# A change to a kernel

A Trainium2 kernel in Tile for eight cores. Each change is traced through the code before it is run; then its result is given, and at the end why.

## The inputs

From the reference program:

~~~python
kernel_name = 'mk_prb_d1_jaxref_r8_58dbd1'
~~~

The reference program's inputs, by name, type and shape, before any split over the cores:

~~~text
L0_attn_x: bfloat16 [16, 512, 128]
L0_attn_ln_g: bfloat16 [128]
L0_attn_ln_b: bfloat16 [128]
L0_attn_Wq: bfloat16 [128, 128]
L0_attn_bq: bfloat16 [128]
L0_attn_Wk: bfloat16 [128, 128]
L0_attn_bk: bfloat16 [128]
L0_attn_Wv: bfloat16 [128, 128]
L0_attn_bv: bfloat16 [128]
L0_ffn_router_w: bfloat16 [8, 128]
L0_ffn_expert_bias: bfloat16 [8]
L0_ffn_w1: bfloat16 [8, 256, 128]
L0_ffn_w3: bfloat16 [8, 256, 128]
L0_ffn_w2: bfloat16 [8, 128, 256]
L0_ffn_sw1: bfloat16 [2, 256, 128]
L0_ffn_sw3: bfloat16 [2, 256, 128]
L0_ffn_sw2: bfloat16 [2, 128, 256]
~~~

## The kernel

This version passes the check below. Parts that the changes do not touch are left out, as marked.

~~~python
import ml_dtypes
import numpy as np
from concourse import mybir
import concourse.bass as bass
F32 = mybir.dt.float32
BF = mybir.dt.bfloat16
I32 = mybir.dt.int32
U32 = mybir.dt.uint32
AF = mybir.ActivationFunctionType
ALU = mybir.AluOpType
AX = mybir.AxisListType
EPS = 1e-5
SHIFT = 60.0
SAFE_BOUND = 132.0
NT = 23
def input_shard_spec():
    return {"L0_attn_x": (("core_a", "core_b", "hbm"), None, None)}
def _consts():
    p = np.arange(128)
    ident = np.eye(128)
    blockones = (p[:, None] // 8 == np.arange(16)[None, :]).astype(np.float64)
    sel = np.zeros((128, 64))
# ... lines 23 to 25 left out
    before = (p[:, None] < p[None, :]).astype(np.float64)
    row = np.tile(p[None, :].astype(np.float64), (128, 1))
# ... lines 28 to 37 left out
    iota = np.tile(np.arange(8, dtype=np.float32)[None, :], (128, 1))
    e = np.arange(8)
    before8 = np.tile((e[None, :] < e[:, None]).astype(np.float32).reshape(1, 64), (128, 1))
    iota24 = np.tile(np.arange(24, dtype=np.float32)[None, :], (128, 1))
# ... lines 42 to 45 left out
def kernel(tc, ins, outs):
# ... lines 47 to 52 left out
    xn_d = nc.dram_tensor("xn_dram", [1024, 128], BF)
    y_d = nc.dram_tensor("y_dram", [128 * NT, 128], F32)
    with tc.sbuf_pool(name="sb", bufs=1) as sb, tc.sbuf_pool(name="work", bufs=2) as wk, tc.sbuf_pool(
        name="pp", bufs=15
    ) as pp, tc.sbuf_pool(name="wp", bufs=4) as wpool, tc.sbuf_pool(name="gp", bufs=3) as gp, tc.psum_pool(name="psS", bufs=3) as psS, tc.psum_pool(name="psB", bufs=1) as psB:
        x_sb = sb.tile([128, 2, 4, 128], BF, name="x_sb")
        for b in range(2):
            nc.sync.dma_start(out=x_sb[:, b], in_=x[b].rearrange("(p j) d -> p j d", p=128))
        bfc = sb.tile([128, 976], BF, name="bfc")
        nc.scalar.dma_start(out=bfc[:, 0:208], in_=bfc_d[:, 0:208])
        fc = sb.tile([128, 237], F32, name="fc")
        ident, blk, sel = bfc[:, 0:128], bfc[:, 128:144], bfc[:, 144:208]
        before, row128 = bfc[:, 208:336], bfc[:, 336:464]
# ... lines 66 to 69 left out
        w1s = sb.tile([128, 4, 128], BF, name="w1s")
        w3s = sb.tile([128, 4, 128], BF, name="w3s")
        w2s = sb.tile([128, 2, 2, 128], BF, name="w2s")
        wcat = sb.tile([128, 3, 16, 128], BF, name="wcat")
        xg = sb.tile([128, 24, 128], BF, name="xg")
        w2r = xg[:, 0:16].rearrange("p (a e) d -> p a e d", a=2)
        wts = {}
        xrT = sb.tile([128, 2, 512], BF, name="xrT")
        wqkv = sb.tile([128, 3, 128], BF, name="wqkv")
        def tload(dst, src):
            nc.sync.dma_start(out=dst, in_=src, transpose=True)
        tload(w1s[:].rearrange("p t h -> p (t h)"), ins["L0_ffn_sw1"].rearrange("e h d -> (e h) d"))
        for i, n in enumerate(("L0_attn_Wq", "L0_attn_Wk", "L0_attn_Wv")):
            nc.sync.dma_start(out=wqkv[:, i], in_=ins[n][:, :])
        tload(xrT[:].rearrange("p b t -> p (b t)"), x.rearrange("b t d -> (b t) d"))
        nc.sync.dma_start(out=fc[:], in_=fc_d[:, :])
        nc.sync.dma_start(out=bfc[:, 208:464], in_=bfc_d[:, 208:464])
        def late_loads():
            tload(wcat[:, 0].rearrange("p t h -> p (t h)"), ins["L0_ffn_w1"].rearrange("e h d -> (e h) d"))
            tload(wcat[:, 1].rearrange("p t h -> p (t h)"), ins["L0_ffn_w3"].rearrange("e h d -> (e h) d"))
            tload(w2r.rearrange("p a e d -> p a (e d)"), ins["L0_ffn_w2"].rearrange("e d h -> (e d) h"))
            for a in range(2):
                nc.sync.dma_start(out=wcat[:, 2].rearrange("p (e a) d -> p a e d", a=2)[:, a], in_=w2r[:, a])
            nc.sync.dma_start(out=bfc[:, 464:976], in_=bfc_d[:, 464:976])
        def small_loads():
            tload(w3s[:].rearrange("p t h -> p (t h)"), ins["L0_ffn_sw3"].rearrange("e h d -> (e h) d"))
            tload(w2s[:].rearrange("p a e d -> p a (e d)"), ins["L0_ffn_sw2"].rearrange("e d h -> (e d) h"))
        vecs = sb.tile([128, 3], BF, name="vecs")
        for i, n in enumerate(("L0_attn_ln_g", "L0_attn_ln_b", "L0_attn_bq")):
            nc.gpsimd.dma_start(out=vecs[:, i : i + 1], in_=ins[n][:].rearrange("(p o) -> p o", o=1))
        bv = sb.tile([128, 128], BF, name="bv")
        nc.gpsimd.dma_start(
            out=bv[:], in_=ins["L0_attn_bv"][:].rearrange("(o p) -> o p", o=1).to_broadcast([128, 128])
        )
        rw_n = sb.tile([8, 128], BF, name="rw_n")
        nc.gpsimd.dma_start(out=rw_n[:], in_=ins["L0_ffn_router_w"][:, :])
        eb = sb.tile([128, 8], BF, name="eb")
        nc.gpsimd.dma_start(
            out=eb[:], in_=ins["L0_ffn_expert_bias"][:].rearrange("(o p) -> o p", o=1).to_broadcast([128, 8])
        )
        epsc = sb.tile([128, 1], F32, name="epsc")
        nc.vector.memset(epsc[:, 0:1], EPS)
        onesb = sb.tile([128, 128], BF, name="onesb")
        nc.vector.memset(onesb[:], 1.0)
        kg = sb.tile([128, 4, 2, 512], BF, name="kg")
        vp = sb.tile([128, 2, 4, 16, 32], BF, name="vp")
        def clear_v(b, eng):
            eng.memset(vp[:, b].rearrange("p k h c -> p (k h c)").bitcast(F32), 0.0)
            eng.memset(vp[:, b, :, :, 8:9], 1.0)
        clear_v(0, nc.vector)
        warm = sb.tile([128, 2], F32, name="warm")
        nc.scalar.activation(warm[:, 0:1], epsc[:, 0:1], AF.Sqrt)
        bc = lambda ap, sh: ap.to_broadcast(sh)
        mv = sb.tile([128, 2, 4, 2], F32, name="mv")
        rs = sb.tile([128, 2, 2, 4], F32, name="rs")
        xn = sb.tile([128, 2, 4, 128], BF, name="xn")
        xb = sb.tile([128, 2, 4, 128], BF, name="xb")
        xnT = sb.tile([128, 2, 512], BF, name="xnT")
        xaT = sb.tile([128, 2, 512], BF, name="xaT")
        sts = sb.tile([128, 2, 4, 6], F32, name="sts")
        def stat(b, j):
            nc.vector.bn_stats(sts[:, b, j], x_sb[:, b, j])
        def aggr(b, j):
            nc.vector.bn_aggr(mv[:, b, j], sts[:, b, j])
        ve = sb.tile([128, 2, 2, 4], F32, name="ve")
        mhalf = sb.tile([128, 8], F32, name="mhalf")
        nc.vector.memset(mhalf[:], -0.5)
        def var_eps(b, kind):
            if kind:
                nc.vector.tensor_scalar(ve[:, b, 1], mv[:, b, :, 1], 1.0 + EPS, EPS * EPS, ALU.mult, ALU.add)
            else:
                nc.vector.tensor_scalar(ve[:, b, 0], mv[:, b, :, 1], EPS, None, ALU.add)
        def rstd_pow(out_, in_):
            nc.gpsimd.tensor_tensor(out_, in_, mhalf[:, 0 : in_.shape[1]], ALU.pow)
        nmr = sb.tile([128, 2, 4], F32, name="nmr")
        def norm_rows(b, kind, js=range(4)):
            dst = (xn, xb)[kind]
            for j in js:
                rstd = rs[:, b, kind, j : j + 1]
                if b == 0:
                    nc.vector.tensor_scalar(
                        dst[:, b, j], x_sb[:, b, j], mv[:, b, j, 0:1], rstd, ALU.subtract, ALU.mult
                    )
                else:
                    nc.gpsimd.tensor_scalar(
                        dst[:, b, j], x_sb[:, b, j], rstd, nmr[:, kind, j : j + 1], ALU.mult, ALU.add
                    )
        tps = {}
        def norm_t(b, kind, tag):
            tp = tps[b, kind] = bank(tag, BF, "tp")
            for j in range(4):
                nc.tensor.transpose(tp[:, j * 128 : j * 128 + 128], (xn, xb)[kind][:, b, j], ident)
        def norm_evac(b, kind):
            if kind == 0:
                if b == 0:
                    nc.scalar.activation(xnT[:, b], tps[b, 0][:], AF.Copy)
                else:
                    nc.vector.tensor_copy(xnT[:, b], tps[b, 0][:])
            else:
                nc.vector.tensor_scalar(xaT[:, b], tps[b, 1][:], vecs[:, 0:1], vecs[:, 1:2], ALU.mult, ALU.add)
        def bank(tag, dtype=F32, name="bk"):
            return (psS if tag == "S" else psB).tile([128, 512], dtype, name=name, tag=tag)
        scr = sb.tile([128, 2048], BF, name="scr")
        ggs = sb.tile([128, 2, 4, 512], BF, name="ggs")
        def gate(dst, hp, w):
            th = scr[:].bitcast(F32).rearrange("p (a t) -> p a t", a=2)
            nc.scalar.activation(th[:, :, 0:w], hp[:, :, 0:w], AF.Tanh, scale=0.5)
            nc.vector.scalar_tensor_tensor(dst, th[:, :, 0:w], 1.0, hp[:, :, 0:w], ALU.add, ALU.mult)
        def shared_h1(b, pair):
            hp = psS.tile([128, 2, 512], F32, name="hp", tag="S")
            u = 2 * pair
            for i in range(2):
                nc.tensor.matmul(hp[:, i], lhsT=w1s[:, u + i], rhs=xnT[:, b], start=True, stop=True)
            if b == 0:
                nc.scalar.activation(ggs[:, b, u : u + 2], hp[:], AF.Silu)
            else:
                gate(ggs[:, b, u : u + 2], hp, 512)
        def shared_h3(b, u, tag):
            h3 = bank(tag, name="h3")
            nc.tensor.matmul(h3[:], lhsT=w3s[:, u], rhs=xnT[:, b], start=True, stop=True)
            nc.vector.tensor_tensor(ggs[:, b, u], h3[:], ggs[:, b, u], ALU.mult)
        base = sb.tile([128, 2, 4, 128], F32, name="base")
        def shared_w2(b, tag, qts=range(4)):
            fp = bank(tag, name="fp")
            for qt in qts:
                for u in range(4):
                    nc.tensor.matmul(
                        fp[:, qt * 128 : qt * 128 + 128],
                        lhsT=ggs[:, b, u, qt * 128 : qt * 128 + 128],
                        rhs=w2s[:, u % 2, u // 2],
                        start=(u == 0),
                        stop=(u == 3),
                    )
            bv_ = base[:, b].rearrange("p q d -> p (q d)")
            xv = x_sb[:, b].rearrange("p q d -> p (q d)")
            if b == 0:
                nc.vector.tensor_tensor(bv_, fp[:], xv, ALU.add)
            else:
                nc.vector.scalar_tensor_tensor(bv_, fp[:], 0.5, xv, ALU.mult, ALU.add)
        idx = sb.tile([128, 24], U32, name="idx")
        s_u = sb.tile([128, 2, 8], U32, name="s_u")
        wch = sb.tile([128, 2, 8], F32, name="wch")
        ek = sb.tile([1, 24], I32, name="ek")
        xgT, ggr = {}, {}
        gg1 = sb.tile([128, 2, 512], BF, name="gg1")
        ysb = sb.tile([128, 512], F32, name="ysb")
        yg = wcat[:, 0:2].rearrange("p m u d -> p (m u d)").bitcast(F32).rearrange("p (t c d) -> p t c d", t=8, c=2)
        def tiles(g):
            return range(4 * g, min(4 * g + 4, NT))
        def dispatch(g):
            for k in tiles(g):
                nc.gpsimd.indirect_dma_start(
                    out=xg[:, k],
                    out_offset=None,
                    in_=xn_d[:, :],
                    in_offset=bass.IndirectOffsetOnAxis(ap=idx[:, k : k + 1], axis=0),
                )
        def fetch(g):
            wts[g] = wpool.tile([128, 4, 3, 2, 128], BF, name="wt")
            for i, k in enumerate(tiles(g)):
                v = nc.values_load(
                    ek[0:1, k : k + 1],
                    engines=[mybir.EngineType.SP],
                    min_val=0,
                    max_val=14,
                    skip_runtime_bounds_check_because="clamped to 7 and doubled when computed",
                )
                nc.sync.dma_start(out=wts[g][:, i], in_=wcat[:, :, bass.ds(v, 2)])
        def turn(g):
            n = len(tiles(g))
            xgT[g] = gp.tile([128, 4, 128], BF, name="xgT")
            nc.sync.dma_start(
                out=xgT[g][:, 0:n], in_=xg[:, 4 * g : 4 * g + n].rearrange("p a d -> p (a d)"), transpose=True
            )
        def routed_h1(g):
            hp = psS.tile([128, 2, 512], F32, name="hp", tag="S")
            w = 128 * len(tiles(g))
            for h in range(2):
                for i, k in enumerate(tiles(g)):
                    nc.tensor.matmul(
                        hp[:, h, 128 * i : 128 * i + 128],
                        lhsT=wts[g][:, i, 0, h],
                        rhs=xgT[g][:, i],
                        start=True,
                        stop=True,
                    )
            ggr[g] = gg1
            gate(ggr[g][:, :, 0:w], hp, w)
        def routed_h3(g, h, tag):
            h3 = bank(tag, name="h3")
            w = 128 * len(tiles(g))
            for i, k in enumerate(tiles(g)):
                nc.tensor.matmul(
                    h3[:, 128 * i : 128 * i + 128], lhsT=wts[g][:, i, 1, h], rhs=xgT[g][:, i], start=True, stop=True
                )
            nc.vector.tensor_tensor(ggr[g][:, h, 0:w], h3[:, 0:w], ggr[g][:, h, 0:w], ALU.mult)
        def routed_w2(g, tag):
            yp = bank(tag, name="y")
            n = len(tiles(g))
            for i, k in enumerate(tiles(g)):
                for h in range(2):
                    nc.tensor.matmul(
                        yp[:, 128 * i : 128 * i + 128],
                        lhsT=ggr[g][:, h, 128 * i : 128 * i + 128],
                        rhs=wts[g][:, i, 2, h],
                        start=(h == 0),
                        stop=(h == 1),
                    )
            nc.vector.tensor_copy(ysb[:, 0 : 128 * n], yp[:, 0 : 128 * n])
            nc.sync.dma_start(
                out=y_d[512 * g : 512 * g + 128 * n, :].rearrange("(a p) d -> p a d", p=128),
                in_=ysb[:, 0 : 128 * n].rearrange("p (a d) -> p a d", d=128),
            )
        def collect(t):
            for c in range(2):
                nc.gpsimd.indirect_dma_start(
                    out=yg[:, t, c],
                    out_offset=None,
                    in_=y_d[:, :],
                    in_offset=bass.IndirectOffsetOnAxis(ap=s_u[:, c, t : t + 1], axis=0),
                )
        def combine(t):
            for c in range(2):
                bt = base[:, t // 4, t % 4]
                nc.vector.scalar_tensor_tensor(bt, yg[:, t, c], wch[:, c, t : t + 1], bt, ALU.mult, ALU.add)
        qT = sb.tile([128, 2, 512], BF, name="qT")
        qx = sb.tile([128, 3, 2, 512], BF, name="qx")
        kT = sb.tile([128, 2, 512], BF, name="kT")
        kc = sb.tile([128, 2, 512], BF, name="kc")
        nkb = sb.tile([128, 2], F32, name="nkb")
        def QG(g, b, cols, r):
            return qT[r, b, cols] if g == 0 else qx[r, g - 1, b, cols]
        ps = {}
        bqs = sb.tile([128, 1], F32, name="bqs")
        def q_part(b, tag):
            pq = bank(tag, name="pq")
            nc.tensor.matmul(pq[:], lhsT=wqkv[:, 0], rhs=xaT[:, b], start=True, stop=True)
            ps["q", b] = pq
        def q_evac(b):
            if b == 0:
                nc.scalar.activation(qT[:, b], ps["q", b][:], AF.Identity, bias=bqs[:], scale=8.0**-0.5)
            else:
                nc.vector.tensor_scalar(qT[:, b], ps["q", b][:], vecs[:, 2:3], 8.0**-0.5, ALU.add, ALU.mult)
        def q_copies(b):
            nc.sync.dma_start(out=qx[:, :, b], in_=qT[:, b].unsqueeze(1).to_broadcast([128, 3, 512]))
        def k_part(b, tag):
            pk = bank(tag, name="pk")
            nc.tensor.matmul(pk[:], lhsT=wqkv[:, 1], rhs=xaT[:, b], start=True, stop=True)
            ps["k", b] = pk
        def k_evac(b):
            nc.vector.tensor_scalar(
                kT[:, b], ps["k", b][:], 1.0, 0.0, ALU.mult, ALU.add, accum_out=nkb[:, b : b + 1]
            )
            nc.vector.tensor_scalar(nkb[:, b : b + 1], nkb[:, b : b + 1], -1.0 / 512, None, ALU.mult)
        def k_centre(b):
            eng = nc.vector if b else nc.gpsimd
            eng.tensor_scalar(kc[:, b], kT[:, b], 1.0, nkb[:, b : b + 1], ALU.mult, ALU.add)
        def k_mask(b, gs):
            for g in gs:
                if b or g == 0:
                    nc.vector.tensor_scalar(
                        kg[:, g, b], kT[:, b], nkb[:, b : b + 1], kmask[:, g : g + 1], ALU.add, ALU.mult
                    )
                else:
                    nc.gpsimd.tensor_scalar(kg[:, g, b], kc[:, b], kmask[:, g : g + 1], 0.0, ALU.mult, ALU.add)
        def v_part(b, tag):
            pv = psB.tile([128, 4, 128], F32, name="pv", tag=tag)
            for kt in range(4):
                nc.tensor.matmul(
                    pv[:, kt], lhsT=xaT[:, b, kt * 128 : kt * 128 + 128], rhs=wqkv[:, 2], start=True, stop=True
                )
            ps["v", b] = pv
        def v_evac(b):
            nc.vector.tensor_tensor(
                vp[:, b, :, :, 0:8],
                ps["v", b][:].rearrange("p k (h d) -> p k h d", d=8),
                bc(bv[:].rearrange("p (h d) -> p h d", d=8).unsqueeze(1), [128, 4, 16, 8]),
                ALU.add,
            )
        rt = {}
        def router_a(tag):
            rp = bank(tag, BF, "rp")
            nc.tensor.transpose(rp[:, 0:8], rw_n[:], ident[0:8, 0:8])
            rt["rwT"] = sb.tile([128, 8], BF, name="rwT")
            nc.vector.tensor_copy(rt["rwT"][:], rp[:, 0:8])
        def router_mm(tag):
            rwT = rt["rwT"]
            lp = rt["lp"] = psB.tile([128, 9, 8], F32, name="lp", tag=tag)
            for t in range(8):
                lhs = xrT[:, t // 4].rearrange("d (p j) -> d j p", j=4)[:, t % 4]
                nc.tensor.matmul(lp[:, t], lhsT=lhs, rhs=rwT[:], start=True, stop=True)
            nc.tensor.matmul(lp[:, 8], lhsT=onesb[:], rhs=rwT[:], start=True, stop=True)
        def router_steps():
            lp = rt["lp"]
            S = [128, 8, 8]
            ls = sb.tile([128, 9, 8], F32, name="ls")
            nc.vector.tensor_copy(ls[:], lp[:])
            yield
            lg = sb.tile(S, F32, name="lg")
            t1 = sb.tile(S, F32, name="t1")
# ... lines 370 to 383 left out
            mx = sb.tile(S, F32, name="mx")
            ix = sb.tile(S, U32, name="ix")
# ... lines 386 to 388 left out
            df = rt["df"] = sb.tile([128, 8], F32, name="df")
# ... lines 390 to 393 left out
            oh = sb.tile([128, 2, 8, 8], F32, name="oh")
# ... lines 395 to 397 left out
            m = sb.tile([128, 64], BF, name="m")
            flat = lambda ap: ap.rearrange("p t e -> p (t e)")
            nc.vector.tensor_tensor(m[:], flat(oh[:, 0]), flat(oh[:, 1]), ALU.add)
            yield
            rk = bank(rt["tag"], name="rk")
            nc.tensor.matmul(rk[:, 64:72], lhsT=onesb[:], rhs=m[:, 0:8], start=True, stop=False, skip_group_check=True)
            for t in range(1, 8):
# ... lines 405 to 414 left out
            nq = sb.tile([128, 8], F32, name="nq")
            nc.vector.tensor_scalar(nq[:], rk[:, 64:72], 1.0 / 128, None, ALU.mult)
            yield
            c88 = sb.tile(S, F32, name="c88")
            nc.vector.tensor_tensor(c88[:], bc(iota8.unsqueeze(1), S), bc(nq[:].unsqueeze(2), S), ALU.is_lt)
            te = sb.tile([128, 8], F32, name="te")
# ... lines 421 to 424 left out
            tb = sb.tile([128, 8], F32, name="tb")
            nc.vector.tensor_reduce(tb[:], c88[:], op=ALU.add, axis=AX.X)
            yield
            sl = sb.tile(S, F32, name="sl")
# ... lines 429 to 436 left out
            sf = sb.tile([128, 16], F32, name="sf")
# ... lines 438 to 441 left out
            au = sb.tile([128, 16], U32, name="au")
            nc.vector.tensor_scalar(au[:], su, 7, None, ALU.logical_shift_right)
            af = sb.tile([128, 16], F32, name="af")
            nc.vector.tensor_copy(af[:], au[:])
            bf = sb.tile([128, 16], F32, name="bf")
            nc.vector.scalar_tensor_tensor(bf[:], af[:], -128.0, sf[:], ALU.mult, ALU.add)
            yield
            oa = sb.tile([128, 2, 8, 24], BF, name="oa")
            A = [128, 16, 24]
            oa3 = oa[:].rearrange("p c t a -> p (c t) a")
            nc.vector.tensor_tensor(oa3, bc(iota24.unsqueeze(1), A), bc(af[:].unsqueeze(2), A), ALU.is_equal)
            pa = sb.tile([128, 16, 2, 24], BF, name="pa")
# ... lines 454 to 458 left out
            yield
            ob = scr[:].rearrange("p (i b) -> p i b", b=128)
            for i in range(16):
                eng = nc.vector if i < 11 else nc.gpsimd
                eng.tensor_scalar(ob[:, i], row128, bf[:, i : i + 1], None, ALU.is_equal)
            yield
            ik = bank(rt["tag"], name="ik")
            for i in range(16):
                nc.tensor.matmul(
# ... lines 468 to 473 left out
            ee = sb.tile([1, 8], F32, name="ee")
            nc.vector.tensor_tensor(ee[:], tb[0:1], te[0:1], ALU.add)
            ce = sb.tile([1, 24, 8], F32, name="ce")
            E8 = [1, 24, 8]
            nc.vector.tensor_tensor(ce[:], bc(ee[:].unsqueeze(1), E8), bc(iota24[0:1].unsqueeze(2), E8), ALU.is_le)
            ef = sb.tile([1, 24], F32, name="ef")
            nc.vector.tensor_reduce(ef[:], ce[:], op=ALU.add, axis=AX.X)
            nc.vector.tensor_scalar(ek[:], ef[:], 7.0, 2.0, ALU.min, ALU.mult)
            ih = sb.tile([128, 24], F32, name="ih")
            nc.vector.tensor_scalar(ih[:], ik[:, 24:48], 128.0, None, ALU.mult)
            nc.vector.tensor_tensor(idx[:], ih[:], ik[:, 0:24], ALU.add)
            yield
        def router_th():
            th = rt["th"] = sb.tile([128, 8], F32, name="th")
            nc.scalar.activation(th[:], rt["df"][:], AF.Tanh, scale=0.5)
        def router_weights():
            th = rt["th"]
            nc.vector.tensor_scalar(wch[:, 0], th[:], 0.25, 0.25, ALU.mult, ALU.add)
            nc.vector.tensor_scalar(wch[:, 1], th[:], -0.25, 0.25, ALU.mult, ALU.add)
        yall = sb.tile([128, 2, 4, 4, 4, 8], F32, name="yall")
        flag = sb.tile([1, 2], I32, name="flag")
        sq = scr[:, 0:1024].rearrange("p (i t) -> p i t", i=2)
        bd = {}
        def squares(b):
            eng = nc.vector if b else nc.gpsimd
            eng.tensor_tensor(sq[:, 0], qT[:, b], qT[:, b], ALU.mult)
            eng.tensor_tensor(sq[:, 1], kc[:, b], kc[:, b], ALU.mult)
        def bound_mm(tag):
            np_ = bank(tag, name="np")[:, 0:128].rearrange("p (t i h) -> p t i h", t=4, i=2)
            for t in range(4):
                for i in range(2):
                    nc.tensor.matmul(
                        np_[:, t, i], lhsT=sq[:, i, t * 128 : t * 128 + 128], rhs=blk, start=True, stop=True
                    )
            bd["np"] = np_
        def bound_a():
            bd["nm"] = wk.tile([128, 32], F32, name="nm")
            nc.vector.tensor_reduce(bd["nm"][:], bd["np"].rearrange("p t i h -> p (i h) t"), op=ALU.max, axis=AX.X)
        def bound_b(tag):
            tp = bank(tag, name="nmT")[0:32, 0:128]
            nc.tensor.transpose(tp, bd["nm"][:], identf)
            bd["cm"] = wk.tile([32, 1], F32, name="cm32")
            nc.vector.tensor_reduce(bd["cm"][:], tp, op=ALU.max, axis=AX.X)
        def bound_c(tag, b):
            rp = bank(tag, name="rowp")[0:1, 0:32]
            nc.tensor.matmul(rp, lhsT=bd["cm"][:], rhs=identf[0:32, 0:32], start=True, stop=True)
            row = wk.tile([1, 32], F32, name="row")
            nc.vector.tensor_copy(row[:], rp)
            nc.vector.tensor_tensor(row[:, 0:16], row[:, 0:16], row[:, 16:32], ALU.mult)
            bm = wk.tile([1, 1], F32, name="bm")
            nc.vector.tensor_reduce(bm[:], row[:, 0:16], op=ALU.max, axis=AX.X)
            nc.vector.tensor_scalar(flag[:, b : b + 1], bm[:], SAFE_BOUND * SAFE_BOUND, None, ALU.is_le)
        cmx = sb.tile([128, 4, 16], F32, name="cmx")
        cmb = sb.tile([128, 4, 16], BF, name="cmb")
        cmt = sb.tile([16, 4, 128], BF, name="cmt")
        def true_max(b):
            for h in range(16):
                j, g = h // 4, h % 4
                r = slice(32 * j, 32 * j + 32)
                for qp in range(2):
                    s2 = psS.tile([128, 2, 512], F32, name="s2", tag="S")
                    for i in range(2):
                        q0 = (2 * qp + i) * 128
                        nc.tensor.matmul(
                            s2[:, i], lhsT=QG(g, b, slice(q0, q0 + 128), r), rhs=kg[r, g, b], start=True, stop=True
                        )
                    nc.vector.tensor_reduce(cmx[:, 2 * qp : 2 * qp + 2, h], s2[:], op=ALU.max, axis=AX.X)
            nc.vector.tensor_scalar(cmb[:], cmx[:], -1.0, SHIFT, ALU.mult, ALU.add)
            cp = psB.tile([16, 4, 128], BF, name="cmp", tag="m0")
            for qt in range(4):
                nc.tensor.transpose(cp[:, qt], cmb[:, qt], ident)
            nc.vector.tensor_copy(cmt[:], cp[:])
            for g in range(4):
                nc.vector.tensor_scalar(kg[:, g, b], kg[:, g, b], spare[:, g : g + 1], None, ALU.add)
                pl = psB.tile([128, 512], F32, name="pl", tag="m1")
                nc.tensor.matmul(
                    pl[:], lhsT=place[0:16, g], rhs=cmt[:].rearrange("h q t -> h (q t)"), start=True, stop=True
                )
                qd = qT[:, b] if g == 0 else qx[:, g - 1, b]
                nc.vector.scalar_tensor_tensor(qd, qd, kept[:, g : g + 1], pl[:], ALU.mult, ALU.add)
        outt = sb.tile([128, 2, 4, 4, 4, 8], BF, name="outt")
        ptiles, avt = {}, {}
        groups = [(b, qh, g) for b in range(2) for qh in range(2) for g in range(4)]
        def halves(G, kp):
            i = G - 12
            return i // 2, 2 * (i % 2) + kp
        def scores_half(G, kp, split):
            qp, g = halves(G, kp)
            ss = [psS.tile([128, 2, 4, 2, 64], F32, name="s", tag="S") for _ in range(2)]
            for jps in ((1,), (0,)) if split else ((0, 1),):
                for kt in range(4):
# ... lines 565 to 576 left out
                for jp in jps:
                    p = ptiles[G, kp, jp] = pp.tile([128, 2, 4, 128], BF, name="p")
                    nc.scalar.activation(p[:], ss[jp][:].rearrange("k j t q p -> k j t (q p)"), AF.Exp, bias=-SHIFT)
        def scores(G, kp, split=False, redo=False):
            b, qh, g = groups[G]
            if G >= 12:
                scores_half(G, kp, split)
                return
            ss = [psS.tile([128, 2, 2, 256], F32, name="s", tag="S") for _ in range(2)]
            for jps in ((1,), (0,)) if split else ((0, 1),):
                for k2 in range(2):
                    kt = 2 * kp + k2
                    for jp in jps:
                        for j in (2 * jp, 2 * jp + 1):
                            r = slice(32 * j, 32 * j + 32)
                            nc.tensor.matmul(
                                ss[j // 2][:, j % 2, k2],
                                lhsT=kg[r, g, b, kt * 128 : kt * 128 + 128],
                                rhs=QG(g, b, slice(qh * 256, qh * 256 + 256), r),
                                start=True,
                                stop=True,
                            )
                for jp in jps:
                    if not redo:
                        ptiles[G, kp, jp] = pp.tile([128, 2, 2, 256], BF, name="p")
                    nc.scalar.activation(ptiles[G, kp, jp][:], ss[jp][:], AF.Exp, bias=-SHIFT)
        def weighted(G, kp, jps=(0, 1)):
            b, qh, g = groups[G]
            if kp == 0 and 0 in jps:
                avt[G] = psB.tile([128, 512], F32, name="av", tag="m0")
            av = avt[G]
            if G >= 12:
                g = halves(G, kp)[1]
                for kt in range(4):
                    for jp in jps:
                        for i in range(2):
                            j = 2 * jp + i
                            nc.tensor.matmul(
                                av[32 * j : 32 * j + 32, 128 * kp : 128 * kp + 128],
                                lhsT=vp[:, 1, kt, 4 * j + g],
                                rhs=ptiles[G, kp, jp][:, i, kt],
                                start=(kt == 0),
                                stop=(kt == 3),
                                skip_group_check=True,
                            )
                return
            for k2 in range(2):
                kt = 2 * kp + k2
                for jp in jps:
                    for i in range(2):
                        j = 2 * jp + i
                        nc.tensor.matmul(
                            av[32 * j : 32 * j + 32, 0:256],
                            lhsT=vp[:, b, kt, 4 * j + g],
                            rhs=ptiles[G, kp, jp][:, i, k2],
                            start=(kt == 0),
                            stop=(kt == 3),
                            skip_group_check=True,
                        )
        avss = {}
        def av_evac(G, cols=slice(0, 256)):
            avss[G] = wk.tile([128, 256], BF, name="avs")
            nc.vector.tensor_copy(avss[G][:, cols], avt[G][:, cols])
        def finish_half(G, tag, kps=(0, 1)):
            qp, g = halves(G, kps[0])
            n = len(kps)
            r = slice(64 * qp, 64 * qp + 64)
            ypb = psB.tile([128, 512], F32, name="yp", tag=tag)
            yp = ypb[r, 0 : 128 * n].rearrange("p (k q c) -> p k q c", k=n, q=2)
            for i, kp in enumerate(kps):
                for q in range(2):
                    c = 128 * kp + 64 * q
                    nc.tensor.matmul(yp[:, i, q], lhsT=avss[G][:, c : c + 64], rhs=sel, start=True, stop=True)
            normalize(ypb, r, g, n)
        def normalize(ypb, r, g, n, between=None):
            yp = ypb[r, 0 : 128 * n].rearrange("p (k j c) -> p k j c", k=n, c=16)
            rc = wk.tile([128, 2, 8], F32, name="rch")
            nc.vector.reciprocal(rc[r, 0:n], yp[:, :, :, 8])
            if between:
                between()
            nc.vector.tensor_tensor(
                yall[r, 1, 2:4].rearrange("p q j g d -> p g (q j) d")[:, g : g + n],
                yp[:, :, :, 0:8],
                bc(rc[r, 0:n].unsqueeze(3), [r.stop - r.start, n, 8, 8]),
                ALU.mult,
            )
        def weighted_direct(ypb, kp, jp):
            for q in range(2):
                for j in (2 * jp, 2 * jp + 1):
                    c = 64 * q + 16 * j
                    for kt in range(4):
                        nc.tensor.matmul(
                            ypb[64:128, c : c + 16],
                            lhsT=ptiles[15, kp, jp][:, j % 2, kt, 64 * q : 64 * q + 64],
                            rhs=vp[:, 1, kt, 4 * j + 2 + kp, 0:16],
                            start=(kt == 0),
                            stop=(kt == 3),
                        )
        def finish(G, tag="m1"):
            if G >= 12:
                finish_half(G, tag)
                return
            b, qh, g = groups[G]
            avs = avss.pop(G)
            ypb = psB.tile([128, 512], F32, name="yp", tag=tag)
            yp = ypb[:, 0:128].rearrange("p (q j c) -> p q j c", q=2, j=4)
            for q in range(2):
                nc.tensor.matmul(
                    yp[:, q].rearrange("p j c -> p (j c)"),
                    lhsT=avs[:, q * 128 : q * 128 + 128],
                    rhs=sel,
                    start=True,
                    stop=True,
                )
            rc = wk.tile([128, 2, 4], F32, name="rc")
            nc.vector.reciprocal(rc[:], yp[:, :, :, 8])
            qs = slice(2 * qh, 2 * qh + 2)
            nc.vector.tensor_tensor(
                yall[:, b, qs, :, g], yp[:, :, :, 0:8], bc(rc[:].unsqueeze(3), [128, 2, 4, 8]), ALU.mult
            )
        def last_add(qp, g0, g1):
            r = slice(64 * qp, 64 * qp + 64)
            merge = lambda ap: ap[r, 1, 2:4].rearrange("p q j g d -> p (q j) (g d)")[:, :, 8 * g0 : 8 * g1]
            nc.vector.tensor_tensor(
                merge(outt),
                merge(yall),
                base[r, 1, 2:4].rearrange("p q (j e) -> p (q j) e", j=4)[:, :, 8 * g0 : 8 * g1],
                ALU.add,
            )
        every = sb.tile([128, 4, 8, 256], BF, name="every")
        def send(c, r=slice(0, 128)):
            b, qh = c // 2, c % 2
            qs = slice(2 * qh, 2 * qh + 2)
            src = outt[r, b, qs].rearrange("p q j g d -> p (q j g d)")
            if c < 3:
                nc.vector.tensor_tensor(
                    src,
                    yall[:, b, qs].rearrange("p q j g d -> p (q j g d)"),
                    base[:, b, qs].rearrange("p q d -> p (q d)"),
                    ALU.add,
                )
            got = every[r, c]
            name = "s%d_%d" % (c, r.start)
            with tc.collective(replica_groups=[list(range(8))], shared_outs=[got], sems=1, stream=name) as cc:
                (recv,) = cc.sems
                inc = cc.remote_dma_broadcast_einops(got, src, remote_sem=recv, repeat="R p f -> S p R f")
                cc.wait_inc(recv, inc, acquire=[got])
            ov = out.rearrange("(r b) (p h f) d -> b h p r (f d)", b=2, p=128, h=2)[b, qh, r]
            half = ov.shape[0] // 2
            for h in (slice(0, half), slice(half, 2 * half)):
                nc.sync.dma_start(out=ov[h], in_=got[h])
        def send_last():
            rs_ = [slice(64, 88), slice(88, 128)]
            src = [outt[r, 1, 2:4].rearrange("p q j g d -> p (q j g d)") for r in rs_]
            got = [every[r, 3] for r in rs_]
            with tc.collective(replica_groups=[list(range(8))], shared_outs=got, sems=2, stream="last") as cc:
# ... lines 733 to 736 left out
                for g, inc, sem in zip(got, incs, cc.sems):
                    cc.wait_inc(sem, inc, acquire=[g])
            for g, r, queue in zip(got, rs_, (nc.scalar, nc.sync)):
                ov = out.rearrange("(r b) (p h f) d -> b h p r (f d)", b=2, p=128, h=2)[1, 1, r]
                queue.dma_start(out=ov, in_=g)
        E = mybir.EngineType
        A, B = "m0", "m1"
        with tc.manual_schedule(engines={E.PE, E.Activation, E.DVE, E.Pool, E.SP}):
            def keep_warm(n, pool, tag):
                wm = pool.tile([128, 512], F32, name="wm", tag=tag)
                for i in range(n):
                    nc.tensor.matmul(
                        wm[:].rearrange("p (a c) -> p a c", a=4),
                        lhsT=onesb[:],
                        rhs=onesb[:].unsqueeze(1).to_broadcast([128, 4, 128]),
                        start=True,
                        stop=True,
                    )
            keep_warm(10, psS, "S")
            clear_v(1, nc.gpsimd)
            stat(0, 0)
            for j in range(1, 4):
# ... lines 759 to 768 left out
            norm_rows(0, 1)
            norm_t(0, 1, A)
            norm_rows(0, 0)
            norm_t(0, 0, B)
            norm_evac(0, 1)
            norm_evac(0, 0)
            nc.vector.tensor_scalar(bqs[:], vecs[:, 2:3], 8.0**-0.5, None, ALU.mult)
            k_part(0, A)
            q_part(0, "S")
            q_evac(0)
            k_evac(0)
            q_copies(0)
            k_mask(0, (0,))
            small_loads()
            nc.sync.dma_start(out=xn_d[0:512, :].rearrange("(j p) d -> p j d", p=128), in_=xn[:, 0])
            late_loads()
            k_centre(0)
            shared_h1(0, 0)
            shared_h1(0, 1)
            k_mask(0, (1,))
            squares(0)
            stat(1, 1)
            stat(1, 2)
            aggr(1, 0)
            stat(1, 3)
            aggr(1, 1)
            aggr(1, 2)
            aggr(1, 3)
            var_eps(1, 0)
            var_eps(1, 1)
            rstd_pow(merged(rs, 1), merged(ve, 1))
            router_a(B)
            router_mm(B)
            rt["tag"] = B
            scores(0, 0)
            v_part(0, A)
            R = router_steps()
            step = lambda: next(R)
            step()
            step()
            v_evac(0)
            nc.vector.scalar_tensor_tensor(
                nmr[:], rs[:, 1], -1.0, bc(mv[:, 1, :, 0].unsqueeze(1), [128, 2, 4]), ALU.mult, ALU.mult
            )
            step()
            scores(0, 1)
            bound_mm(A)
            step()
            norm_rows(1, 0)
            k_mask(0, (2, 3))
            norm_rows(1, 1)
            bound_a()
            step()
            step()
            bound_b(A)
            step()
            bound_c(A, 0)
            scores(1, 0)
            step()
            step()
            step()
            scores(1, 1)
            step()
            step()
            nc.sync.dma_start(out=xn_d[512:1024, :].rearrange("(j p) d -> p j d", p=128), in_=xn[:, 1])
            router_th()
            def redo_if_unsafe(b, spec):
                v = nc.values_load(flag[0:1, b : b + 1], min_val=0, max_val=1)
                with tc.If(v == 0):
                    true_max(b)
                    for G in spec:
                        for kp in range(2):
                            scores(G, kp, redo=True)
            redo_if_unsafe(0, (0, 1))
            def av(G):
                weighted(G, 0)
                weighted(G, 1)
                av_evac(G)
            h1_at = {5: (0,), 6: (1,), 7: (2,), 8: (3,), 9: (4,), 10: (5,)}
            h3_at = {G + 1: gg for G, gg in h1_at.items()}
            w2_at = h3_at
            late = False
            for G in range(2, 16):
                g = G - 5
                if G == 8:
                    redo_if_unsafe(1, ())
                scores(G, 0)
                if G == 2:
                    step()
                    step()
                    av(0)
                    step()
                elif G == 3:
                    router_weights()
                    dispatch(0)
                    fetch(0)
                    dispatch(1)
                    dispatch(2)
                    dispatch(3)
                    dispatch(4)
                    dispatch(5)
                    turn(0)
                    fetch(1)
                    finish(1)
                    norm_t(1, 1, B)
                    norm_evac(1, 1)
                    k_part(1, B)
                    k_evac(1)
                else:
                    finish(G - 2)
                if G == 4:
                    q_part(1, A)
                    q_evac(1)
                    k_centre(1)
                    squares(1)
                    q_copies(1)
                    turn(1)
                    fetch(2)
                    norm_t(1, 0, B)
                    norm_evac(1, 0)
                if G == 5:
                    shared_h3(0, 0, A)
                    shared_h3(0, 1, B)
                    bound_mm(A)
                    bound_a()
                for gg in h3_at.get(G, ()):
                    routed_h3(gg, 0, A)
                    routed_h3(gg, 1, B)
                if G == 15:
                    for t in (6, 7):
                        combine(t)
                    last_add(0, 0, 4)
                    send(3, slice(0, 64))
                scores(G, 1, split=late)
                late = False
                av(G - 1)
                if G == 2:
                    finish(0)
                    step()
                if G == 3:
                    v_part(1, B)
                    v_evac(1)
                if G == 4:
                    k_mask(1, range(4))
                if G == 5:
                    bound_b(B)
                    bound_c(B, 1)
                    shared_h3(0, 2, A)
                    shared_h3(0, 3, B)
                if G == 6:
                    shared_w2(0, B)
                for gg in w2_at.get(G, ()):
                    routed_w2(gg, A)
                for gg in h1_at.get(G, ()):
                    routed_h1(gg)
                    late = True
                if G in (5, 6, 7):
                    turn(G - 3)
                    fetch(G - 2)
                if G == 8:
                    turn(5)
                if G == 11:
                    for t in range(8):
                        collect(t)
                if G in (11, 12):
                    shared_h1(1, G - 11)
                    late = True
                if G in (12, 13):
                    shared_h3(1, 2 * (G - 12), A)
                    shared_h3(1, 2 * (G - 12) + 1, B)
                if G == 13:
                    shared_w2(1, B)
                if G == 12:
                    combine(0)
                    combine(1)
                    send(0)
                if G == 13:
                    combine(2)
                    combine(3)
                    send(1)
                if G == 14:
                    combine(4)
                    combine(5)
                    send(2)
            last = slice(64, 128)
            yp2 = psB.tile([128, 512], F32, name="yp2", tag=B)
            weighted_direct(yp2, 0, 0)
            weighted_direct(yp2, 0, 1)
            finish_half(14, A)
            yp3 = psS.tile([128, 512], F32, name="yp3", tag="S")
            weighted_direct(yp3, 1, 0)
            weighted_direct(yp3, 1, 1)
            normalize(yp2, last, 2, 1, between=lambda: last_add(1, 0, 2))
# ... lines 962 to 965 left out
~~~

## The check

Each version is built for the chip and then run in the instruction-level simulator with its race detector on. The run must end, and the outputs must be finite and agree with the reference within bounds. A version can fail by a data race, a semaphore race, a deadlock, NaN or inf, wrong values, a read of memory that it has not written, or a refusal by the build. The simulator fills memory that was never written with NaN and refuses most reads of bytes that still belong to an earlier tile. Tile gives a tile its slot at its first write; tiles of one tag take their slots in the order in which the code first writes them, while other ready work may be reordered; a deadlock over slots is found when the kernel is built.

## Change 1, to the kernel above

~~~diff
--- before.py
+++ after.py
@@ -171,10 +171,15 @@
             return (psS if tag == "S" else psB).tile([128, 512], dtype, name=name, tag=tag)
         scr = sb.tile([128, 2048], BF, name="scr")
         ggs = sb.tile([128, 2, 4, 512], BF, name="ggs")
-        def gate(dst, hp, w):
-            th = scr[:].bitcast(F32).rearrange("p (a t) -> p a t", a=2)
+        th = scr[:].bitcast(F32).rearrange("p (a t) -> p a t", a=2)
+        opened = []
+        def open_gate(dst, hp, w):
             nc.scalar.activation(th[:, :, 0:w], hp[:, :, 0:w], AF.Tanh, scale=0.5)
-            nc.vector.scalar_tensor_tensor(dst, th[:, :, 0:w], 1.0, hp[:, :, 0:w], ALU.add, ALU.mult)
+            opened.append((dst, hp, w))
+        def shut_gate():
+            for dst, hp, w in opened:
+                nc.vector.scalar_tensor_tensor(dst, th[:, :, 0:w], 1.0, hp[:, :, 0:w], ALU.add, ALU.mult)
+            opened.clear()
         def shared_h1(b, pair):
             hp = psS.tile([128, 2, 512], F32, name="hp", tag="S")
             u = 2 * pair
@@ -183,7 +188,7 @@
             if b == 0:
                 nc.scalar.activation(ggs[:, b, u : u + 2], hp[:], AF.Silu)
             else:
-                gate(ggs[:, b, u : u + 2], hp, 512)
+                open_gate(ggs[:, b, u : u + 2], hp, 512)
         def shared_h3(b, u, tag):
             h3 = bank(tag, name="h3")
             nc.tensor.matmul(h3[:], lhsT=w3s[:, u], rhs=xnT[:, b], start=True, stop=True)
@@ -254,7 +259,7 @@
                         stop=True,
                     )
             ggr[g] = gg1
-            gate(ggr[g][:, :, 0:w], hp, w)
+            open_gate(ggr[g][:, :, 0:w], hp, w)
         def routed_h3(g, h, tag):
             h3 = bank(tag, name="h3")
             w = 128 * len(tiles(g))
@@ -322,7 +327,7 @@
             )
             nc.vector.tensor_scalar(nkb[:, b : b + 1], nkb[:, b : b + 1], -1.0 / 512, None, ALU.mult)
         def k_centre(b):
-            eng = nc.vector if b else nc.gpsimd
+            eng = nc.vector
             eng.tensor_scalar(kc[:, b], kT[:, b], 1.0, nkb[:, b : b + 1], ALU.mult, ALU.add)
         def k_mask(b, gs):
             for g in gs:
@@ -497,7 +502,7 @@
         def squares(b):
             eng = nc.vector if b else nc.gpsimd
             eng.tensor_tensor(sq[:, 0], qT[:, b], qT[:, b], ALU.mult)
-            eng.tensor_tensor(sq[:, 1], kc[:, b], kc[:, b], ALU.mult)
+            nc.vector.tensor_tensor(sq[:, 1], kc[:, b], kc[:, b], ALU.mult)
         def bound_mm(tag):
             np_ = bank(tag, name="np")[:, 0:128].rearrange("p (t i h) -> p t i h", t=4, i=2)
             for t in range(4):
@@ -539,13 +544,13 @@
                         )
                     nc.vector.tensor_reduce(cmx[:, 2 * qp : 2 * qp + 2, h], s2[:], op=ALU.max, axis=AX.X)
             nc.vector.tensor_scalar(cmb[:], cmx[:], -1.0, SHIFT, ALU.mult, ALU.add)
-            cp = psB.tile([16, 4, 128], BF, name="cmp", tag="m0")
+            cp = psS.tile([16, 4, 128], BF, name="cmp", tag="S")
             for qt in range(4):
                 nc.tensor.transpose(cp[:, qt], cmb[:, qt], ident)
             nc.vector.tensor_copy(cmt[:], cp[:])
             for g in range(4):
                 nc.vector.tensor_scalar(kg[:, g, b], kg[:, g, b], spare[:, g : g + 1], None, ALU.add)
-                pl = psB.tile([128, 512], F32, name="pl", tag="m1")
+                pl = bank("S", name="pl")
                 nc.tensor.matmul(
                     pl[:], lhsT=place[0:16, g], rhs=cmt[:].rearrange("h q t -> h (q t)"), start=True, stop=True
                 )
@@ -785,8 +790,8 @@
             k_centre(0)
             shared_h1(0, 0)
             shared_h1(0, 1)
+            squares(0)
             k_mask(0, (1,))
-            squares(0)
             stat(1, 1)
             stat(1, 2)
             aggr(1, 0)
@@ -797,40 +802,38 @@
             var_eps(1, 0)
             var_eps(1, 1)
             rstd_pow(merged(rs, 1), merged(ve, 1))
+            scores(0, 0)
             router_a(B)
+            bound_mm(A)
+            bound_a()
             router_mm(B)
+            bound_b(A)
             rt["tag"] = B
-            scores(0, 0)
-            v_part(0, A)
             R = router_steps()
             step = lambda: next(R)
             step()
+            bound_c(A, 0)
             step()
-            v_evac(0)
+            scores(0, 1)
             nc.vector.scalar_tensor_tensor(
                 nmr[:], rs[:, 1], -1.0, bc(mv[:, 1, :, 0].unsqueeze(1), [128, 2, 4]), ALU.mult, ALU.mult
             )
             step()
-            scores(0, 1)
-            bound_mm(A)
             step()
             norm_rows(1, 0)
+            nc.sync.dma_start(out=xn_d[512:1024, :].rearrange("(j p) d -> p j d", p=128), in_=xn[:, 1])
             k_mask(0, (2, 3))
             norm_rows(1, 1)
-            bound_a()
+            step()
+            v_part(0, A)
             step()
             step()
-            bound_b(A)
-            step()
-            bound_c(A, 0)
             scores(1, 0)
             step()
+            v_evac(0)
             step()
             step()
             scores(1, 1)
-            step()
-            step()
-            nc.sync.dma_start(out=xn_d[512:1024, :].rearrange("(j p) d -> p j d", p=128), in_=xn[:, 1])
             router_th()
             def redo_if_unsafe(b, spec):
                 v = nc.values_load(flag[0:1, b : b + 1], min_val=0, max_val=1)
@@ -845,104 +848,107 @@
                 weighted(G, 1)
                 av_evac(G)
             h1_at = {5: (0,), 6: (1,), 7: (2,), 8: (3,), 9: (4,), 10: (5,)}
-            h3_at = {G + 1: gg for G, gg in h1_at.items()}
-            w2_at = h3_at
             late = False
             for G in range(2, 16):
-                g = G - 5
-                if G == 8:
-                    redo_if_unsafe(1, ())
+                now = h1_at.get(G - 1, ())
+                before_ = h1_at.get(G - 2, ())
                 scores(G, 0)
                 if G == 2:
                     step()
                     step()
+                    step()
+                    step()
                     av(0)
+                elif G == 3:
                     step()
-                elif G == 3:
-                    router_weights()
+                    finish(0)
                     dispatch(0)
                     fetch(0)
                     dispatch(1)
-                    dispatch(2)
-                    dispatch(3)
-                    dispatch(4)
-                    dispatch(5)
-                    turn(0)
-                    fetch(1)
-                    finish(1)
-                    norm_t(1, 1, B)
-                    norm_evac(1, 1)
-                    k_part(1, B)
-                    k_evac(1)
+                    router_weights()
                 else:
                     finish(G - 2)
-                if G == 4:
-                    q_part(1, A)
-                    q_evac(1)
-                    k_centre(1)
-                    squares(1)
-                    q_copies(1)
-                    turn(1)
-                    fetch(2)
-                    norm_t(1, 0, B)
-                    norm_evac(1, 0)
+                for gg in before_:
+                    routed_w2(gg, A)
                 if G == 5:
-                    shared_h3(0, 0, A)
-                    shared_h3(0, 1, B)
-                    bound_mm(A)
-                    bound_a()
-                for gg in h3_at.get(G, ()):
-                    routed_h3(gg, 0, A)
-                    routed_h3(gg, 1, B)
+                    bound_c(A, 1)
+                    k_mask(1, (2, 3))
+                if G == 14:
+                    shared_w2(1, A)
+                if G == 12:
+                    for t in range(8):
+                        collect(t)
+                shut_gate()
                 if G == 15:
                     for t in (6, 7):
                         combine(t)
                     last_add(0, 0, 4)
                     send(3, slice(0, 64))
+                av(G - 1)
                 scores(G, 1, split=late)
                 late = False
-                av(G - 1)
+                for gg in now:
+                    routed_h3(gg, 0, B)
+                    routed_h3(gg, 1, A)
+                if G == 5:
+                    redo_if_unsafe(1, ())
+                for gg in h1_at.get(G, ()):
+                    routed_h1(gg)
+                    late = True
                 if G == 2:
-                    finish(0)
                     step()
                 if G == 3:
-                    v_part(1, B)
-                    v_evac(1)
+                    finish(1)
+                    norm_t(1, 1, B)
+                    norm_evac(1, 1)
+                    k_part(1, A)
+                    k_evac(1)
+                    q_part(1, B)
+                    q_evac(1)
+                    q_copies(1)
+                    turn(0)
+                    fetch(1)
+                    turn(1)
+                    for gg in range(2, 6):
+                        dispatch(gg)
                 if G == 4:
-                    k_mask(1, range(4))
+                    k_centre(1)
+                    squares(1)
+                    shared_h3(0, 0, A)
+                    shared_h3(0, 1, B)
+                    bound_mm(A)
+                    bound_a()
+                    fetch(2)
+                    turn(2)
+                    fetch(3)
+                    k_mask(1, (0, 1))
+                    bound_b(B)
                 if G == 5:
-                    bound_b(B)
-                    bound_c(B, 1)
                     shared_h3(0, 2, A)
                     shared_h3(0, 3, B)
                 if G == 6:
+                    turn(3)
+                    v_part(1, B)
+                    v_evac(1)
+                if G == 7:
+                    fetch(4)
+                    turn(4)
+                    norm_t(1, 0, B)
+                    norm_evac(1, 0)
+                if G == 8:
+                    fetch(5)
+                    turn(5)
                     shared_w2(0, B)
-                for gg in w2_at.get(G, ()):
-                    routed_w2(gg, A)
-                for gg in h1_at.get(G, ()):
-                    routed_h1(gg)
-                    late = True
-                if G in (5, 6, 7):
-                    turn(G - 3)
-                    fetch(G - 2)
-                if G == 8:
-                    turn(5)
-                if G == 11:
-                    for t in range(8):
-                        collect(t)
                 if G in (11, 12):
                     shared_h1(1, G - 11)
                     late = True
                 if G in (12, 13):
-                    shared_h3(1, 2 * (G - 12), A)
-                    shared_h3(1, 2 * (G - 12) + 1, B)
+                    shared_h3(1, 2 * (G - 12), B)
+                    shared_h3(1, 2 * (G - 12) + 1, A)
                 if G == 13:
-                    shared_w2(1, B)
-                if G == 12:
                     combine(0)
                     combine(1)
                     send(0)
-                if G == 13:
                     combine(2)
                     combine(3)
                     send(1)
~~~

### Trace

1. The diff, in order.
   - `gate` splits into `open_gate` (Tanh into `th`, the fp32 view of `scr`) and `shut_gate` (DVE multiply, list `opened`). `shared_h1(1,…)` and `routed_h1` use it, so `hp` (tag S) lives longer.
   - `k_centre(0)` and the second product of `squares(0)` move from Pool to DVE.
   - `true_max`: `cp` and `pl` move from m0/m1 to tag S.
   - Prologue: `squares(0)`, `scores`, the bound chain, `v_part(0,A)` and the second `xn_d` store are reordered.
   - Main loop: the placement of steps, av, routed stages, turn, fetch, dispatch, b=1 projections, bound, redo, collect, combine and sends changes.

2. New engine operands. `kc` on DVE is a bf16 tensor with an immediate and a `[P,1]` fp32 pointer, which the b=1 form already has. `kc*kc` on DVE is SBUF to SBUF from partition 0. Both are legal. `sq[:,0]` (Pool) and `sq[:,1]` (DVE) are disjoint, and both are written before `bound_mm(A)`.

3. Is the router generator still exhausted exactly? Old calls: 12 in the prologue, 4 at G=2, total 16. New prologue: 1, 2, then two after `nmr` (4), one after `norm_rows(1, 1)` (5), two after `v_part` (7), one (8), two after `v_evac` (10). G=2 adds four plus one (15); G=3 adds one (16). The totals agree, and `idx` and `ek` are written before `dispatch(0)` and `fetch(0)`.

4. `router_th` now runs after 10 steps, not 12. Is `rt["df"]` set? Counting back from call 16, the visible yields are ik 16, ob at most 15, pa 14, bf 13, tb 12, nq 11, m 10. `df` precedes the `m` yield, so it is set by call 10 at the latest. Hidden yields only move it earlier.

5. Bank B and the router. `lp`, `rk` and `ik` use B; only `router_a(B)` precedes them. The bound chain and `v_part(0)` use A, and `finish(0)` now follows call 16, so no B tile is requested in the middle of the router. `rk` may still be live at `redo_if_unsafe(0, …)`; `pl` and `cp` in S do not ask for m1 or m0 there. `cp` is 1 KiB and `pl` 2 KiB per partition, within S's 4 KiB slot.

6. Bank A from `k_part(0, A)` on: `pk`, `np`, `nmT`, `rowp`, `pv`, and at G=2 `av`. Each one's DVE reader comes before the next writer: `k_evac`, `bound_a`, the reduce in `bound_b`, the copy in `bound_c`, `v_evac`. PE and DVE meet in the order router_a, bound_mm, bound_a, router_mm, bound_b, with no backward wait.

7. Can the longer `hp` starve S (3 slots of two banks)? G=5: scores(5,1) takes two, and `routed_h1(0)` takes a slot freed by an Exp or already idle. G=6: `scores(6, 0)` needs two slots beside `hp`, exactly 3. `shut_gate()` then frees `hp` before `scores(6, 1)`. Before that shut, DVE does `finish(4)`, whose PE work is in B. At G=12, `hp` of `shared_h1(1,0)` stands beside two score tiles, again 3. The redo at G=5 comes before `routed_h1(0)`, so no `hp` is open across the If. No cycle.

8. Is `th` overwritten before its shut? Tanh at G=5 is shut at G=6 before `routed_h1(1)`; the last routed one, G=10, is shut at G=11 before `shared_h1(1,0)`; that is shut at G=12 before `shared_h1(1,1)`, which is shut at G=13. `sq` for b=1 is written and read at G=4, after `ob` was read in call 16 (G=3) and before the first Tanh. `opened.clear()` prevents repeats.

9. Is the single `gg1` safe? Group 0 is shut at G=6, then h3 at G=6, and w2 at G=7 through `before_`, which stands ahead of G=7's `shut_gate()` writing group 1. Middle: group 3 opens at 8, shut and h3 at 9, w2 at 10 before group 4's shut. Last: group 5 opens at 10, shut 11, w2 at 12. The write follows the read each time.

10. Pool slots for weights (4): fetch 0,1 at G=3 and 2,3 at G=4 fill them. `fetch(4)` at G=7 follows `routed_w2(0)` earlier in G=7; `fetch(5)` at G=8 follows `routed_w2(1)`. Slots for `xgT` (3): turns 0,1 at G=3, 2 at G=4; `turn(3)` at G=6 follows `routed_h3(0)`, `turn(4)` follows `routed_h3(1)` at G=7, `turn(5)` follows group 2's at G=8. The SP queue never waits on later code. Every dispatch precedes its turn, and `xn_d`'s second store now follows `norm_rows(1, 0)`, which writes `xn[:, 1]`.

11. `p` tiles (15) and `avs` (2). The peak is 8 + 2 at G=2 before `av(0)`. For `avs`: av(0), av(1) at G=2; `finish(0)` at G=3 precedes `av(2)`; `finish(1)` precedes av(3). Later, `finish(G-2)` precedes `av(G-1)`. Both fit, and each finish occurs once.

12. Batch 1 operands. `xaT` G=3; k and q G=3; `k_mask` 0,1 at G=4 and 2,3 at G=5; flag from `bound_c(A, 1)` at G=5, then redo; first use in scores(8). `v_evac(1)` at G=6 precedes weighted(8) at G=9. `xnT[:,1]` at G=7 precedes G=11. All written first.

13. Tail. `collect` at G=12 follows `routed_w2(5)`, and its target `yg` over `wcat` follows `fetch(5)` at G=8. `base` b=0 comes at G=8, combined at G=13. `shared_h3(1,2..3)` at G=13 follows that trip's shut; `shared_w2(1, A)` at G=14 precedes combine(4). `send(2)` at G=14 follows `finish(11)` at G=13, and `finish(13)` precedes `last_add` at G=15. The bodies of `send_last`, `scores_half` and lines 962–965 are partly left out; no changed name is known to reach them.

14. Weighing: no fault is established. The riskiest new access is `hp` and `th` held across `scores(G, 0)`; `shut_gate()` ahead of `scores(G, 1)` and after `routed_w2` closes both the slot and the `gg1` question. The forecast is a pass, with residual doubt in the unseen router yields.

Verdict before the run: it passes the check (chance of passing: 85 in 100).

### Result

The version passed the check.

## Why change 1 passed

A near version deadlocked:

~~~text
concourse.bass_interp.DeadlockException: Deadlock detected!
Tile s2_1498 (needed by I-1497, BassTileConditionalBlock from kernel.py::840) is waiting for a slot of tag 'S' of pool 'psS' (bufs=3); only 1 of that tag's slots is held (by hp_1440), but this control-flow block can't start until as many are free as its body uses.
If the tiles on a line above must be live at the same time, raise bufs= for their tag or give some of them another tag.
Core 0, ins I-1675, InstMatmult from kernel.py::597 deadlocked waiting for instruction I-1640, InstTensorScalarPtr from kernel.py::558 to complete in instruction I-1675
[cut]
~~~

From that version to this one:

~~~diff
--- before.py
+++ after.py
@@ -871,5 +871,8 @@
                 for gg in before_:
                     routed_w2(gg, A)
-                if G == 13:
+                if G == 5:
+                    bound_c(A, 1)
+                    k_mask(1, (2, 3))
+                if G == 14:
                     shared_w2(1, A)
                 if G == 12:
@@ -888,4 +891,6 @@
                     routed_h3(gg, 0, B)
                     routed_h3(gg, 1, A)
+                if G == 5:
+                    redo_if_unsafe(1, ())
                 for gg in h1_at.get(G, ()):
                     routed_h1(gg)
@@ -920,8 +925,6 @@
                     bound_b(B)
                 if G == 5:
-                    bound_c(B, 1)
                     shared_h3(0, 2, A)
                     shared_h3(0, 3, B)
-                    k_mask(1, (2, 3))
                 if G == 6:
                     turn(3)
@@ -937,5 +940,4 @@
                     turn(5)
                     shared_w2(0, B)
-                    redo_if_unsafe(1, (8,))
                 if G in (11, 12):
                     shared_h1(1, G - 11)
~~~

The easiest place to break was the runtime `tc.If` inside `redo_if_unsafe(1, …)`. Its body `true_max` now takes `s2`, `cp` and `pl` from tag S, which has `bufs=3`. `open_gate` only queues its last reader, the DVE multiply, so a tile `hp` stays live until the next trip's `shut_gate()`.

What keeps it right is `if G == 5:` with `redo_if_unsafe(1, ())`, placed before `routed_h1(gg)`, whose first trip is that one. No `hp` is open there. `bound_c(A, 1)` and `k_mask(1, (2, 3))` come earlier in the trip, so the flag and masked keys exist, and scores(8) follows, so no redo list is needed.

The near version put `redo_if_unsafe(1, (8,))` at G == 8, after that trip's `routed_h1`. The message shows `s2_1498` waiting and one slot held by `hp_1440`, likely group 3's. Its `shut_gate()` comes at G = 9, behind the block, which cannot start until its slots are free: a cycle. The rule comes from the message: a control-flow block starts only when as many slots are free as its body takes for new tiles. The original redo at G == 8 was safe because `gate` read `hp` at once, before the block.

On a chip. No chip run of this version is shown, and a pass in the simulator leaves that open.

The trace in hindsight. The forecast was right. Step 7 decided it: "The redo at G=5 comes before `routed_h1(0)`, so no `hp` is open across the If." No conclusion is false here, but step 5's "only `router_a(B)` precedes them" overlooks `norm_t(0, 0, B)`, whose tile `norm_evac(0, 0)` reads before the router starts. The recount agrees: 10 + 5 + 1 = 16 router calls, at most 10 `p` tiles of 15, four weight slots refilled only after `routed_w2`. Step 14 ranked `hp` across `scores(G, 0)` as riskiest; the near version shows that the If is where it broke, a point step 7 had closed. Step 4 holds whatever the left-out yields of `router_steps` are, since they only move `df` earlier; step 13 left `send_last`, `scores_half` and the tail unchecked, and the pass settles that for this check.

To carry over. When a change lets a PSUM tile stay live into a later trip, check every runtime `tc.If` between its write and its last reader: the block starts only when all slots its body takes for new tiles are free, so a reader placed after the block, on an engine whose order `tc.manual_schedule` keeps, deadlocks it when the live tile leaves too few.
